# A change to a kernel

A Trainium2 kernel in raw Bass. Each change is traced through the code before it is run; then its result is given, and at the end why.

## The inputs

From the reference program:

~~~python
kernel_name = 'mk_conv_preact_d4_conv_nchw128_r4_27c86f'
~~~

The reference program's inputs, by name, type and shape:

~~~text
x: float32 [2, 32, 64, 64]
L0_conv_mean_table: float32 [16, 16, 32]
L0_conv_std_table: float32 [16, 16, 32]
L0_conv_weight: float32 [1, 32, 1, 1]
L0_conv_bias: float32 [1, 32, 1, 1]
L1_conv_gn_weight: float32 [32]
L1_conv_gn_bias: float32 [32]
L1_conv_w1: float32 [64, 32]
L1_conv_b1: float32 [64]
L1_conv_w2: float32 [32, 64]
L1_conv_b2: float32 [32]
L2_conv_ln_w: float32 [32]
L2_conv_ln_b: float32 [32]
L2_conv_W_in: float32 [128, 32]
L2_conv_conv_w: float32 [64, 4]
L2_conv_conv_b: float32 [64]
L2_conv_W_xproj: float32 [34, 64]
L2_conv_W_dt: float32 [64, 2]
L2_conv_b_dt: float32 [64]
L2_conv_A_log: float32 [64, 16]
L2_conv_D: float32 [64]
L2_conv_W_out: float32 [32, 64]
L3_conv_weight: float32 [32, 288]
L3_conv_offset_w: float32 [18, 32, 3, 3]
L3_conv_mask_w: float32 [9, 32, 3, 3]
~~~

## The kernel

This version passes the check below. Parts that the changes do not touch are left out, as marked.

~~~python
import concourse.bass as bass
import numpy as np
from concourse import mybir
from contextlib import ExitStack
F32 = mybir.dt.float32
BF16 = mybir.dt.bfloat16
U32 = mybir.dt.uint32
ALU = mybir.AluOpType
ACT = mybir.ActivationFunctionType
AX = mybir.AxisListType
P = 128
B, C, H, W = 2, 32, 64, 64
L = H * W
HALF = L // 2
BANK = 512
WP = W + 2
DI = 64
DS = 16
PAIRS = DS // 2
CHUNK = 1024
NCHUNK = L // CHUNK
# ... lines 22 to 29 left out
GROUPS = L // P
QUARTER = L // 4
GN_EPS = 1e-5
ROUND = 12582912.0
(M_IDENT, M_OWN, M_PRE, M_PAIR, M_CENTER, M_MEAN, M_LAP, M_DOWN, M_UPR, M_UP, M_UP0, M_PICKB) = range(12)
NMAT = 12
(V_W0, V_B0, V_GNW, V_GNB, V_B1, V_B2, V_LNW, V_LNB, V_CB, V_BDT, V_D) = range(11)
# ... lines 37 to 44 left out
W_CONV = W_INX + 128
W_INZ = W_CONV + 128
W_BC = W_INZ + 128
W_DTA = W_BC + 96
W_DTB = W_DTA + 64
W_OUT = W_DTB + 128
W_SUM = W_OUT + 32
W_OFF = W_SUM + 128
W_L3 = W_OFF + 3 * 32
NW = W_L3 + 4 * 32
# ... lines 55 to 66 left out
def build(nc, x, mats, vecs, wts, bic, anchors, base, sel, out):
    ctx = ExitStack()
    with ctx:
        def sb(name, shape, dt=F32):
            return ctx.enter_context(nc.sbuf_tensor(name, shape, dt))
        def sem(name):
            return ctx.enter_context(nc.semaphore(name))
        X = sb("X", [P, HALF])
        mat = sb("mat", [P, NMAT, P])
        vec = sb("vec", [P, NV])
        wt = sb("wt", [P, NW])
        PS = ctx.enter_context(nc.psum_tensor("PS", [P, 8, BANK], F32))
        def M(k, rows=slice(0, P), cols=slice(0, P)):
            return mat[rows, k, cols]
        def V(k, n=1, rows=slice(0, P)):
            return vec[rows, k:k + n]
        ident = M(M_IDENT)
        x_half = x.rearrange("b c (h y) w -> b h c (y w)", h=2)
        vchain = Chain(sem("dve_own"))
        def banks(first, n, rows=slice(0, P)):
            return PS[rows, first:first + n, :].rearrange("p b n -> p (b n)")
# ... lines 88 to 90 left out
        st6 = sb("st6", [P, 4, 6])
        mv = sb("mv", [P, 2])
        S2 = sb("S2", [P, 2])
        tot = sb("tot", [P, 4])
        var = sb("var", [P, 2])
        std = sb("std", [P, 2])
        rstd = sb("rstd", [P, 2])
        mrs = sb("mrs", [P, 2])
        nmrs = sb("nmrs", [P, 1])
# ... lines 100 to 114 left out
        with ExitStack() as stage:
            bicubic = stage.enter_context(nc.sbuf_tensor("bicubic", [P, HALF], F32))
# ... lines 117 to 119 left out
            t1 = stage.enter_context(nc.sbuf_tensor("t1", [P, HALF], F32))
            xb = stage.enter_context(nc.sbuf_tensor("xb", [P, HALF], F32))
# ... lines 122 to 127 left out
            with nc.Block() as block:
                @block.sync
                def _(sp):
# ... lines 131 to 136 left out
                    sp.dma_start(wt[:, :], wts).then_inc(rest_in, 16)
                    sp.wait_ge(rest_in, 32)
                @block.scalar
                def _(act):
# ... lines 141 to 147 left out
                    nc.scalar.activation(xb[:, :], X[:, :], ACT.Identity, bias=V(V_B0)).then_inc(xb_done, 1)
# ... lines 149 to 156 left out
                def _(pe):
                    pe.wait_ge(mat_in, 16)
                    pe.wait_ge(stats0, 1)
                    nc.tensor.matmul(PS[:, 0, 0:2], M(M_OWN), S2[:, :], start=True, stop=True)
                    nc.tensor.matmul(PS[:, 0, 2:4], M(M_PRE), S2[:, :], start=True, stop=True).then_inc(totals0, 1)
                    pe.wait_ge(d_ready, 1)
                    for s in range(2):
                        last = nc.tensor.transpose(PS[0:3, 1, s * P:s * P + P], D[:, s, :], ident)
# ... lines 165 to 174 left out
                def _(v):
# ... lines 176 to 191 left out
                    tell(v, nc.vector.tensor_scalar(pv[:, 0:1], pv[:, 0:1], var[:, 1:2], float(L) / (L - 1), ALU.mult, ALU.mult), sqrt0_go, 2)
# ... lines 193 to 195 left out
                    vchain(v, nc.vector.tensor_scalar(D[:, 0, :], V(V_M3, 3), pv[:, 2:3], None, ALU.mult))
                    vchain(v, nc.vector.tensor_scalar(D[:, 1, :], V(V_M3, 3), pv[:, 1:2], None, ALU.mult))
# ... lines 198 to 201 left out
                    for n in range(4):
# ... lines 203 to 206 left out
                        vchain(v, nc.vector.scalar_tensor_tensor(X[:, cols], t1[:, cols], V(V_W0), xb[:, cols], ALU.mult, ALU.add))
                        gn_bank_stats(v, n)
        with ExitStack() as stage:
            def tile(name, shape, dt=F32):
                return stage.enter_context(nc.sbuf_tensor(name, shape, dt))
            G = tile("G", [P, HALF])
# ... lines 213 to 237 left out
            enh = tile("enh", [P, HALF])
            hid = tile("hid", [P, 2, HALF])
# ... lines 240 to 255 left out
            with nc.Block() as block:
                @block.vector
                def _(v):
# ... lines 259 to 281 left out
                    vchain(v, nc.vector.tensor_tensor(gn2[:, 4:5], gn2[:, 4:5], V(V_GNW), ALU.mult))
                    vchain(v, nc.vector.tensor_tensor(gn2[:, 5:6], tot[:, 0:1], gn2[:, 4:5], ALU.mult))
                    tell(v, nc.vector.tensor_tensor(gn2[:, 5:6], V(V_GNB), gn2[:, 5:6], ALU.subtract), S["affine_ready"])
# ... lines 285 to 341 left out
                    vchain(v, nc.vector.tensor_tensor(cmp[:, :, :], banks(2, 2)[:, 0:TAPS * W].rearrange("p (k x) -> p k x", k=TAPS),
# ... lines 343 to 367 left out
                    for n in range(4):
                        v.wait_ge(S["f_psum"], n + 1)
                        vchain(v, nc.vector.scalar_tensor_tensor(X[:, n * BANK:(n + 1) * BANK], PS[:, n, :], V(V_B2),
# ... lines 371 to 373 left out
                def _(act):
# ... lines 375 to 378 left out
                    for k, sign in enumerate((1.0, -1.0)):
                        nc.scalar.activation(signs[:, k, :], ident, ACT.Copy, scale=sign).then_inc(S["signs_ready"], 1)
# ... lines 381 to 384 left out
                    for j, dst in enumerate((GD, GU)):
                        act.wait_ge(S["shift_done"], j + 1)
                        nc.scalar.activation(dst[:, :, :].rearrange("p x c -> p (x c)"), banks(0, 5)[:, 0:WP * C],
                                             ACT.Copy).then_inc(S["gd_ready"], 1)
                    act.wait_ge(S["affine_ready"], 1)
                    nc.scalar.activation(G[:, :], G[:, :], ACT.Identity, bias=gn2[:, 5:6], scale=gn2[:, 4:5]).then_inc(S["affine_done"], 1)
                    act.wait_ge(S["sim_ready"], 1)
                    nc.scalar.activation(wk[:, :, :], sim[:, :, :], ACT.Exp).then_inc(S["exp_done"], 1)
                    for m in range(8):
                        act.wait_ge(S["h_psum"], m + 1)
                        nc.scalar.activation(hid[:, m % 2, (m // 2) * BANK:(m // 2 + 1) * BANK], PS[:, 4 + m % 4, :],
                                             ACT.Relu, bias=V(V_B1)).then_inc(S["h_ready"], 1)
                @block.tensor
                def _(pe):
                    pe.wait_ge(S["stats1"], 1)
                    nc.tensor.matmul(PS[:, 0, 0:2], M(M_OWN), S2[:, :], start=True, stop=True).then_inc(S["totals1"], 1)
                    pe.wait_ge(S["gn_stats"], 1)
                    nc.tensor.matmul(PS[:, 7, 0:2], M(M_PAIR), gn2[:, 0:2], start=True, stop=True).then_inc(S["gn_totals"], 1)
                    pe.wait_ge(S["gr_ready"], 1)
                    flat = GR[:, :, :].rearrange("p x c -> p (x c)")
                    def shift_rows(k):
                        for n in range(5):
                            hi = min((n + 1) * BANK, WP * C)
                            last = nc.tensor.matmul(PS[:, n, 0:hi - n * BANK], M(k), flat[:, n * BANK:hi], start=True, stop=True)
# ... lines 409 to 411 left out
                    nc.tensor.matmul(PS[:, 6, 0:W], M(M_LAP), avg[:, 1:W + 1], start=True, stop=True).then_inc(S["lap_done"], 1)
# ... lines 413 to 415 left out
                    for dx in (-1, 0, 1):
                        o = PS[:, 5, (1 + dx) * W:(2 + dx) * W]
                        nc.tensor.matmul(o, M(M_UP), VD[:, 1 - dx, 1 + dx:1 + dx + W], start=True, stop=False)
                        last = nc.tensor.matmul(o, M(M_UP0), VD[:, 1 + dx, 1:W + 1], start=False, stop=True)
                    last.then_inc(S["dm_done"], 1)
                    pe.wait_ge(S["mm_ready"], 1)
                    nc.tensor.transpose(PS[0:2, 7, 0:P], mm[:, :], ident).then_inc(S["mmT_done"], 1)
                    pe.wait_ge(S["rn_ready"], 1)
                    nc.tensor.matmul(PS[:, 6, 0:WP], M(M_UPR), rn[:, 1, :], start=True, stop=True)
                    nc.tensor.matmul(PS[:, 6, WP:2 * WP], M(M_DOWN), rn[:, 1, :], start=True, stop=True).then_inc(S["rn_shift_done"], 1)
                    pe.wait_ge(S["mmT_ready"], 1)
                    nc.tensor.transpose(PS[0:2, 7, 0:2], mmT[:, :], M(M_IDENT, slice(0, 2), slice(0, 2))).then_inc(S["mmB_done"], 1)
                    pe.wait_ge(S["mmB_ready"], 1)
                    nc.tensor.matmul(PS[:, 7, 0:2], M(M_PICKB, slice(0, B)), mmB[:, :], start=True, stop=True).then_inc(S["rng_done"], 1)
# ... lines 430 to 446 left out
                    for t, slot in enumerate(order):
                        pe.wait_ge(S["prod_ready"], t + 1)
                        for n in range(4):
                            last = nc.tensor.matmul(PS[:, n, :], ident,
# ... lines 451 to 456 left out
                    def ffn_out(m):
                        n, r = m // 2, m % 2
                        pe.wait_ge(S["h_ready"], m + 1)
                        last = nc.tensor.matmul(PS[64 * r:64 * r + 64, n, :], wt[:, W_TWO:W_TWO + 64],
# ... lines 461 to 463 left out
                    for n in range(4):
                        pe.wait_ge(S["enh_ready"], n + 1)
                        for r in range(2):
                            m = 2 * n + r
                            if m >= 4:
                                pe.wait_ge(S["h_ready"], m - 3)
                            nc.tensor.matmul(PS[:, 4 + m % 4, :], wt[:, W_ONE + P * r:W_ONE + P * r + P],
                                             enh[:, n * BANK:(n + 1) * BANK], start=True, stop=True).then_inc(S["h_psum"], 1)
                        if n:
                            ffn_out(2 * n - 2)
                            ffn_out(2 * n - 1)
                    ffn_out(6)
                    ffn_out(7)
# ... lines 477 to 483 stand in the diff
        bdt20 = sb("bdt20", [P, 1])
        negA = sb("negA", [P, PAIRS])
        selb = sb("selb", [96, 2, PAIRS, P], BF16)
        g = sb("ln_g", [P, HALF])
        xn_in = [[sem(f"xn_in{b}{h}") for h in range(2)] for b in range(B)]
        def load_tokens(engine, b, h, shifts):
            q = 2 * b + h
            for j in shifts:
                first = h * HALF + 3 - j
                n = min(HALF, L - first)
                engine.dma_start(XN[32 * j:32 * j + 32, b, first:first + n], g[32 * q:32 * q + 32, 0:n]).then_inc(xn_in[b][h], 16)
        xn_part = [sem(f"xn_part{k}") for k in range(2)]
        def load_part(engine, k, shifts):
            for j in shifts:
                engine.dma_start(XN[32 * j:32 * j + 32, 0, k * CHUNK + 3 - j:(k + 1) * CHUNK + 3 - j],
                                 g[0:32, k * CHUNK:(k + 1) * CHUNK]).then_inc(xn_part[k], 16)
        scratch = sb("scratch", [P, 9 * CHUNK])
        def chunk_buffer(k, n=1):
            return scratch[:, k * CHUNK:(k + n) * CHUNK]
        sq = scratch[:, 0:HALF]
        selw = scratch[0:96, HALF:2 * HALF]
# ... lines 505 to 516 left out
        def norm_tensor(pe):
            nc.tensor.matmul(PS[0:DI, 7, 0:P], wt[0:2, W_DTA:W_DTA + DI], wt[0:2, W_DTB:W_DTB + P],
                             start=True, stop=True).then_inc(ln["dt_psum"], 1)
            pe.wait_ge(ln["stats"], 1)
            nc.tensor.matmul(PS[:, 0, 0:2], M(M_OWN), S2[:, :], start=True, stop=True).then_inc(ln["totals"], 1)
            def center(n):
                pe.wait_ge(ln["g_ready"], n + 1)
                nc.tensor.matmul(PS[:, n, :], M(M_CENTER), g[:, n * BANK:(n + 1) * BANK], start=True,
                                 stop=True).then_inc(ln["centered"], 1)
            def mean(n):
# ... lines 527 to 529 left out
                nc.tensor.matmul(PS[:, 4 + n, :], M(M_MEAN), sq_part(n), start=True, stop=True).then_inc(ln["var_done"], 1)
            center(0), center(1), mean(0), center(2), mean(1), center(3), mean(2), mean(3)
        def norm_scalar(act):
            nc.scalar.activation(negA[:, :], V(V_A, PAIRS), ACT.Exp).then_inc(ln["expA_done"], 1)
# ... lines 534 to 539 left out
            def inverse(n):
                act.wait_ge(ln["var_done"], n + 1)
                nc.scalar.activation(sq_part(n), PS[:, 4 + n, :], ACT.Ln, bias=V(V_EPS)).then_inc(ln["std_done"], 1)
                act.wait_ge(ln["std_done"], n + 1)
                nc.scalar.activation(sq_part(n), sq_part(n), ACT.Exp, scale=-0.5).then_inc(ln["rstd_done"], 1)
            def affine(n):
# ... lines 546 to 548 left out
                nc.scalar.activation(g[:, n * BANK:(n + 1) * BANK], sq_part(n), ACT.Identity, bias=V(V_LNB), scale=V(V_LNW)
# ... lines 550 to 554 left out
        def norm_vector(v):
            gn_partition_stats(v, banks_done=True).then_inc(ln["stats"], 1)
            v.wait_ge(ln["totals"], 1)
            vchain(v, nc.vector.tensor_copy(tot[:, 0:2], PS[:, 0, 0:2]))
            variance(v, 1, GN_EPS).then_inc(ln["sqrt_go"], 1)
            v.wait_ge(ln["sqrt_done"], 1)
            vchain(v, nc.vector.reciprocal(rstd[:, 0:1], std[:, 0:1]))
            vchain(v, nc.vector.scalar_tensor_tensor(nmrs[:, :], tot[:, 0:1], -1.0, rstd[:, 0:1], ALU.mult, ALU.mult))
            for n in range(4):
                cols = slice(n * BANK, (n + 1) * BANK)
                nc.vector.tensor_scalar(g[:, cols], X[:, cols], rstd[:, 0:1], nmrs[:, :], ALU.mult, ALU.add).then_inc(ln["g_ready"], 1)
            v.wait_ge(ln["g_ready"], 4)
            tell(v, nc.vector.memset(XN[0:96, :, 0:3], 0.0), ln["zeroed"])
            vchain(v, nc.vector.tensor_tensor(wx[:, :], wt[:, W_INX:W_INX + P], wt[:, W_CONV:W_CONV + P], ALU.mult))
            vchain(v, nc.vector.tensor_scalar(bdt20[:, :], V(V_BDT), 20.0, None, ALU.subtract))
            vchain(v, nc.vector.tensor_scalar(diagD[:, :], ident, V(V_D), None, ALU.mult))
            v.wait_ge(ln["expA_done"], 1)
            vchain(v, nc.vector.tensor_scalar(negA[:, :], negA[:, :], -1.0, None, ALU.mult))
            v.wait_ge(ln["dt_psum"], 1)
            vchain(v, nc.vector.memset(wdt[DI:P, :], 0.0))
            tell(v, nc.vector.tensor_copy(wdt[0:DI, :], PS[0:DI, 7, 0:P]), ln["w_done"])
            for n in range(4):
                v.wait_ge(ln["rstd_done"], n + 1)
                nc.vector.tensor_tensor(sq_part(n), PS[:, n, :], sq_part(n), ALU.mult).then_inc(ln["normed"], 1)
            v.wait_ge(ln["sel_in"], 16)
            vchain(v, nc.vector.tensor_copy(selb[:, :, :, :].rearrange("p a b c -> p (a b c)"), selw))
        dl = XN[:, 0, :]
        du = chunk_buffer(0)
# ... lines 583 to 586 left out
        dBC = chunk_buffer(6, 2).rearrange("p (s n) -> p s n", s=2)
        parts = sb("parts", [96, L], BF16)
        prime = sb("prime", [P, 16])
        carry = sb("carry", [P, PAIRS])
        pr = {n: sem("proj_" + n) for n in ("xc_psum", "z_psum", "u_done", "z_done", "dt_psum", "v_ready", "bc_psum",
                                            "hi_done", "r_read", "clamp_done", "exp_done", "log_done", "mid_done", "parts_ready", "delta_ready")}
        sc = {n: sem("scan_" + n) for n in ("b_psum", "c_psum", "b_used", "exp_done", "h_done", "hc_done", "y_done", "y_used",
# ... lines 594 to 601 left out
        G3_0 = sb("G3", [P, GLEN])
        G3s = [G3_0[0:96, :], UZ[0:96, 0:GLEN]]
        resids = [G3_0[:, 0:QUARTER], UZ[:, 0:QUARTER]]
        tabs = [t.rearrange("p (x k c) -> p x k c", k=4, c=C)
                for t in (chunk_buffer(0, 8), XN[:, :, :].rearrange("p b n -> p (b n)"))]
        temps = [XN[:, 0, :], scratch]
        tables = [nc.dram_tensor(f"corner_table_{b}", (L, 4 * C), F32, kind="Internal").ap() for b in range(B)]
        idx_all = sb("idx_all", [P, (B * GROUPS + SLOTS) * TAPS], U32)
        idx_slot = sb("idx_slot", [P, SLOTS, TAPS], U32)
        coef = sb("coef", [P, B * GROUPS, TAPS, 4])
        got = sb("got", [P, SLOTS, TAPS, 4, C])
        got_flat = got[:, :, :, :, :].rearrange("p s t k c -> p (s t k c)")
        log_tmps = [got_flat[:, 0:L], XN[:, 1, :]]
        Bs = [chunk_buffer(1), chunk_buffer(2)]
        dBu = [chunk_buffer(8), got_flat[:, L:L + CHUNK]]
        dus = [chunk_buffer(0), chunk_buffer(4)]
        prodg = sb("prodg", [P, TAPS, 4, C])
# ... lines 619 to 621 left out
        w3 = sb("w3", [P, TAPS, P])
        negy = sb("negy", [P, 1])
        knot = sb("knot", [P, SLOPES])
# ... lines 625 to 629 left out
        xn_flat = XN[:, :, :].rearrange("p b n -> p (b n)")
        ramps = [t.rearrange("p (j n) -> p j n", j=SLOPES)
                 for t in (scratch[:, 0:SLOPES * BANK], scratch[:, SLOPES * BANK:2 * SLOPES * BANK], xn_flat[:, 0:SLOPES * BANK])]
        hats = [UZ[:, 6144:6656]] + [xn_flat[:, 4608 + BANK * k:4608 + BANK * (k + 1)] for k in range(RING - 1)]
        picked = [xn_flat[:, 6144 + BANK * k:6144 + BANK * (k + 1)] for k in range(2)]
        loads = [UZ[:, 1024 + 1024 * k:1024 + 1024 * (k + 1)].rearrange("p (r n) -> p r n", r=2) for k in range(RING)]
        pick_rows = [UZ[:, 4096 + BANK * k:4096 + BANK * (k + 1)] for k in range(PICKS)]
        steps_odd = scratch[:, 8192:9216].rearrange("p (j b c) -> p j b c", j=8, c=C)
        fields_t = UZ[:, 5632:6656]
        fields = UZ[:, 6656:7680].rearrange("p (g k) -> p g k", k=C)
        steps = UZ[:, 6656:6656 + SLOPES * 4 * C].rearrange("p (j b c) -> p j b c", j=SLOPES, c=C)
        w3_rows = UZ[:, 7840:7840 + DENSE * C].rearrange("p (d o) -> p d o", o=C)
# ... lines 642 to 645 left out
        def next_coef(G, slot, n=TAPS):
            return nc.vector.tensor_copy(coef_bank(slot, n), coef[:, bass.ds(G, 1), 0:n, :].rearrange("p o t k -> p (o t k)"))
# ... lines 648 to 651 left out
        def group_gather(pool, b, G, slot, index):
            pool.wait_ge(l3["prod_done"], G + 1)
            pool.nop(nofuse=True)
            for tap in range(NEAR if b else TAPS):
                pool.indirect_dma_start(got[:, slot, tap, :, :].rearrange("p k c -> p (k c)"), None, tables[b],
                                        bass.IndirectOffsetOnAxis(ap=index[:, tap:tap + 1], axis=0)
                                        ).then_inc(gathered[slot], 16)
        def group_weigh(v, G, slot, arrived, n=TAPS):
            v.wait_ge(gathered[slot], arrived)
            v.nop(nofuse=True)
            nc.vector.tensor_copy(idx_slot[:, slot, :], idx_all[:, bass.ds((G + SLOTS) * TAPS, TAPS)])
# ... lines 663 to 678 left out
        def group_pixels(b, g):
            return resids[b][:, bass.ds(g * 32, 32)]
        def group_multiply(pe, b, G, g, slot):
# ... lines 682 to 684 left out
            nc.tensor.matmul(group_psum(slot), ident, group_pixels(b, g), start=True, stop=False)
# ... lines 686 to 716 left out
        def pair_multiply(pe, m):
            pe.wait_ge(l3["col_done"], GROUPS + 2 * m + 2)
            pe.wait_ge(l3["o_read"], 2 * m + 34)
            nc.tensor.matmul(pair_psum(m), ident, pair_pixels(m), start=True, stop=False)
# ... lines 721 to 742 left out
        def vector_turn(v, G):
            if G >= GROUPS:
                pair_weigh(v, G)
            else:
                group_weigh(v, G, G % SLOTS, landed(G), near(G))
        def nothing(k):
            pass
        def project_delta(v, b, c):
            cols = bass.ds(c * CHUNK, CHUNK)
# ... lines 752 to 773 stand in the diff
                    pe.wait_ge(pr["v_ready"], 4 * b + c)
                for n in range(2):
                    last = nc.tensor.matmul(PS[:, 4 + n, :], wdt[:, :], u[:, (2 * c + n) * BANK:(2 * c + n + 1) * BANK],
                                            start=True, stop=True)
# ... lines 778 to 795 stand in the diff
            b_and_c(2)
            between(2)
            b_and_c(3)
            between(3)
        def softplus_exp(act, c):
            cols = slice(c * CHUNK, (c + 1) * CHUNK)
            act.wait_ge(pr["clamp_done"], c + 1)
            nc.scalar.activation(log_tmps[0][:, cols], log_tmps[0][:, cols], ACT.Exp).then_inc(pr["exp_done"], 1)
        def softplus_log(act, c):
            cols = slice(c * CHUNK, (c + 1) * CHUNK)
            act.wait_ge(pr["exp_done"], c + 1)
            nc.scalar.activation(log_tmps[0][:, cols], log_tmps[0][:, cols], ACT.Ln, bias=1.0).then_inc(pr["log_done"], 1)
        def project_first_tensor(pe):
            def u_bank(n):
                if n in (0, 2):
                    pe.wait_ge(xn_part[n // 2], 16 * 4)
                elif n == 4:
                    pe.wait_ge(xn_in[0][1], 16 * 4)
                if n >= 2:
# ... lines 815 to 825 stand in the diff
                    pe.wait_ge(pr["v_ready"], c)
                for n in range(2):
                    last = nc.tensor.matmul(PS[:, 4 + n, :], wdt[:, :], u[:, (2 * c + n) * BANK:(2 * c + n + 1) * BANK],
                                            start=True, stop=True)
                last.then_inc(pr["dt_psum"], 1)
            def b_and_c(c):
                if c:
                    pe.wait_ge(pr["r_read"], c)
                for n in range(2):
                    last = nc.tensor.matmul(PS[0:96, 2 + n, :], wt[:, W_BC:W_BC + 96],
                                            u[:, (2 * c + n) * BANK:(2 * c + n + 1) * BANK], start=True, stop=True)
                last.then_inc(pr["bc_psum"], 1)
            for c in range(NCHUNK):
                u_bank(2 * c), u_bank(2 * c + 1)
                if c:
                    b_and_c(c - 1)
# ... lines 842 to 848 stand in the diff
            pe.wait_ge(pr["parts_ready"], 3)
            broadcast(pe, 0, 1, 0, 0, (sc["b_used"], 2))
            broadcast(pe, 0, 0, 1, 2, (pr["r_read"], 4))
            broadcast(pe, 0, 2, 0, 0, (sc["b_used"], 3))
            pe.wait_ge(pr["parts_ready"], 4)
        def project_first_scalar(act):
# ... lines 855 to 863 stand in the diff
            def middle(c):
                act.wait_ge(pr["r_read"], c + 1)
                nc.scalar.activation(parts[0:DI, c * CHUNK:(c + 1) * CHUNK], resid(c)[0:DI, :], ACT.Copy).then_inc(pr["mid_done"], 1)
            for c in range(NCHUNK):
# ... lines 868 to 874 stand in the diff
            softplus_exp(act, 0), softplus_log(act, 0)
            middle(2)
            copy_b(act, 0)
            high(3)
            softplus_exp(act, 1), softplus_log(act, 1)
            middle(3)
        def project_first_vector(v):
            def preactivation(c):
                cols = slice(c * CHUNK, (c + 1) * CHUNK)
                v.wait_ge(pr["dt_psum"], c + 1)
                nc.vector.tensor_scalar(log_tmps[0][:, cols], banks(4, 2), V(V_BDT), 20.0, ALU.add, ALU.min).then_inc(pr["clamp_done"], 1)
                nc.vector.tensor_scalar(dl[:, cols], banks(4, 2), bdt20[:, :], 0.0, ALU.add, ALU.max).then_inc(pr["v_ready"], 1)
            def left(c):
# ... lines 888 to 890 left out
                    v.wait_ge(pr["parts_ready"], c - 1)
                nc.vector.tensor_tensor(resid(c)[0:DI, :], banks(2, 2, slice(0, DI)), parts[0:DI, c * CHUNK:(c + 1) * CHUNK],
                                        ALU.subtract).then_inc(pr["r_read"], 1)
            def low(c):
                part = parts[0:32, c * CHUNK:(c + 1) * CHUNK]
                v.wait_ge(pr["mid_done"], c + 1)
                nc.vector.tensor_tensor(part, resid(c)[0:32, :], part, ALU.subtract).then_inc(pr["parts_ready"], 1)
            preactivation(0), left(0), preactivation(1), low(0), left(1), preactivation(2), low(1), left(2)
            project_delta(v, 0, 0)
# ... lines 900 to 912 stand in the diff
                                     ACT.Copy).then_inc(pr["hi_done"], 1)
            def middle(c):
                act.wait_ge(pr["r_read"], 4 * b + c + 1)
                nc.scalar.activation(parts[0:DI, c * CHUNK:(c + 1) * CHUNK], resid(c)[0:DI, :], ACT.Copy).then_inc(pr["mid_done"], 1)
            def exp(c):
                act.wait_ge(pr["clamp_done"], 4 * b + c + 1)
                cols = slice(c * CHUNK, (c + 1) * CHUNK)
                nc.scalar.activation(log_tmps[b][:, cols], log_tmps[b][:, cols], ACT.Exp).then_inc(pr["exp_done"], 1)
            def log(c):
# ... lines 922 to 932 stand in the diff
            middle(0), high(2), exp(3), middle(1), log(0)
            between(2)
            high(3), middle(2), log(1), log(2), middle(3), log(3)
            between(3)
        def project_vector(v, b, between=nothing):
            def preactivation(c):
                cols = slice(c * CHUNK, (c + 1) * CHUNK)
                v.wait_ge(pr["dt_psum"], 4 * b + c + 1)
                if b == 1 and c == 0:
                    v.wait_ge(l3["table_in"], 32)
                nc.vector.tensor_scalar(log_tmps[b][:, cols], banks(4, 2), V(V_BDT), 20.0, ALU.add, ALU.min).then_inc(pr["clamp_done"], 1)
                nc.vector.tensor_scalar(dl[:, cols], banks(4, 2), bdt20[:, :], 0.0, ALU.add, ALU.max).then_inc(pr["v_ready"], 1)
            def left(c):
# ... lines 946 to 949 left out
                nc.vector.tensor_tensor(resid(c)[0:DI, :], banks(2 * (c % 2), 2, slice(0, DI)),
                                        parts[0:DI, c * CHUNK:(c + 1) * CHUNK], ALU.subtract).then_inc(pr["r_read"], 1)
            def low(c):
                rows = parts[0:32, c * CHUNK:(c + 1) * CHUNK]
# ... lines 954 to 968 left out
            between(3)
        def broadcast(pe, i, j, which, first, waited):
            i, j = i + j // PAIRS, j % PAIRS
            if waited:
                pe.wait_ge(*waited)
            for n in range(2):
                last = nc.tensor.matmul(PS[:, first + n, :], selb[:, which, j, :],
                                        parts[:, bass.ds(i * CHUNK + n * BANK, BANK)], start=True, stop=True)
            last.then_inc(sc["c_psum" if which else "b_psum"], 1)
# ... lines 978 to 989 stand in the diff
            for j in range(PAIRS):
                s = c * PAIRS + j
                if j in TURN_AFTER:
                    between(TURN_AFTER.index(j))
                broadcast(pe, i, j, 1, 2, (sc["hc_done"], s + 1))
                if j:
                    add_states(pe, c, j - 1)
                else:
                    start_y(pe, i, c)
# ... lines 999 to 1001 left out
        def scan_scalar(act, i, c, between=nothing):
            act.wait_ge(pr["delta_ready"], c + 1)
            for j in range(PAIRS):
                s = c * PAIRS + j
                act.wait_ge(sc["h_done"], s + 1)
                act.nop(nofuse=True)
                nc.scalar.activation(dA[:, j % 2, :], dl[:, bass.ds(i * CHUNK, CHUNK)], ACT.Exp,
                                     scale=negA[:, j:j + 1]).then_inc(sc["exp_done"], 1)
                if j in TURN_AFTER:
# ... lines 1011 to 1017 stand in the diff
            v.wait_ge(pr["log_done"], c + 1)
            tell(v, nc.vector.tensor_tensor(dl[:, tok], dl[:, tok], log_tmps[1][:, tok], ALU.add), pr["delta_ready"], c + 1)
            vchain(v, nc.vector.tensor_tensor(du, dl[:, tok], u[:, tok], ALU.mult))
            for j in range(PAIRS):
                s = c * PAIRS + j
                v.wait_ge(sc["b_psum"], s + 1)
                tell(v, nc.vector.tensor_tensor(banks(0, 2), du, banks(0, 2), ALU.mult), sc["b_used"], s + 2)
                v.wait_ge(sc["exp_done"], s + 1)
                v.wait_ge(sc["hc_done"], s + 1)
                tell(v, nc.vector.tensor_tensor_scan(hs, dA[:, j % 2, :], banks(0, 2), carry[:, j:j + 1], ALU.mult, ALU.add),
                     sc["h_done"], s + 3)
                nc.vector.tensor_copy(carry[:, j:j + 1], hs[:, CHUNK - 1:CHUNK])
                v.wait_ge(sc["c_psum"], s + 1)
                v.wait_ge(sc["y_done"], s + 1)
# ... lines 1032 to 1038 stand in the diff
                s = c * PAIRS + j
                if s + 1 < LAST:
                    broadcast(pe, c, j + 1, 1, 2, (sc["hc_done"], s + 2))
                if s + 3 < LAST:
                    broadcast(pe, c, j + 3, 0, 0, (sc["b_used"], s + 4))
                if j == 0:
                    start_y(pe, c, c)
                add_states(pe, c, j)
                if c == NCHUNK - 1 and j in (5, 6):
                    output_first(pe, j - 5)
        def copy_b(act, s):
            act.wait_ge(sc["dbu_done"], s + 1)
            act.wait_ge(sc["b_psum"], s + 1)
            nc.scalar.activation(Bs[s % 2], banks(0, 2), ACT.Copy).then_inc(sc["b_used"], 1)
        def helped_scalar(act, c):
            act.wait_ge(pr["delta_ready"], c + 1)
            for j in range(PAIRS):
                s = c * PAIRS + j
                act.wait_ge(sc["h_done"], s + 2)
                nc.scalar.activation(banks(6, 2), dl[:, c * CHUNK:(c + 1) * CHUNK], ACT.Exp,
# ... lines 1059 to 1065 left out
        def helped_gpsimd(pool, c):
            pool.wait_ge(sc["du_done"], c + 1)
            for j in range(PAIRS):
# ... lines 1069 to 1072 left out
                if c + 1 < NCHUNK:
                    cols = slice((c + 1) * CHUNK, (c + 2) * CHUNK)
# ... lines 1075 to 1081 left out
        def helped_du(v, c):
# ... lines 1083 to 1085 left out
            nc.vector.tensor_tensor(dus[c % 2], dl[:, c * CHUNK:(c + 1) * CHUNK], u[:, c * CHUNK:(c + 1) * CHUNK],
                                    ALU.mult).then_inc(sc["du_done"], 1)
        def helped_vector(v, c):
            for j in range(PAIRS):
                s = c * PAIRS + j
                v.wait_ge(sc["dbu_done"], s + 3)
                v.wait_ge(sc["exp_done"], s + 1)
                v.wait_ge(sc["hc_done"], s + 1)
                tell(v, nc.vector.tensor_tensor_scan(hs, banks(6, 2), dBu[j % 2], carry[:, j:j + 1], ALU.mult, ALU.add),
# ... lines 1095 to 1111 stand in the diff
            pe.wait_ge(sc["b_used"], LAST + 1)
            pe.wait_ge(sc["y_used"], NCHUNK)
            for h in range(2):
                output_half(pe, 0, h, n)
        def output_tensor(pe, b):
            pe.wait_ge(sc["hc_done"], LAST * (b + 1) + 1)
            for n in range(2 - 2 * b, 4):
                output_half(pe, b, 0, n)
            for n in range(2 - 2 * b, 4):
                if n == 2:
                    pe.wait_ge(sc["y_used"], NCHUNK * (b + 1) + 1)
# ... lines 1123 to 1130 left out
        def prepare(b):
# ... lines 1132 to 1136 left out
            g4 = temp(0, HALF)
            bases, yx, corner0 = (temp(HALF + 2 * n * k, 2 * n).rearrange("p (g k) -> p g k", k=2 * TAPS) for k in range(3))
            msk = temp(HALF + 6 * n, n).rearrange("p (g k) -> p g k", k=TAPS)
            om = scratch[:, 8 * CHUNK:9 * CHUNK].rearrange("p (g k) -> p g k", k=32)
            hat = temp(0, 4 * n).rearrange("p (r g k) -> p r g k", r=2, k=2 * TAPS)
            cm = temp(4 * n, 2 * n).rearrange("p (r g k) -> p r g k", r=2, k=TAPS)
            def load_image(engine, h):
                for j in range(3):
                    first = W + h * HALF - (j - 1)
                    engine.dma_start(G3[32 * j:32 * j + 32, first:first + HALF],
# ... lines 1147 to 1164 left out
            def tensor(pe, between=nothing):
                pe.wait_ge(l3["stats"], b + 1)
                nc.tensor.matmul(PS[rows, 0, 0:2], M(M_OWN, rows, rows), S2[rows, :], start=True, stop=True).then_inc(l3["totals"], 1)
                for n in range(4):
                    pe.wait_ge(l3["corner_ready"], 4 * b + n + 1)
                    nc.tensor.matmul(PS[rows, n, :], M(M_DOWN, rows, rows), tab[rows, 16 * n:16 * n + 16, 0, :],
# ... lines 1171 to 1173 left out
                for n in range(2):
                    for q in range(4):
                        for dy in range(3):
                            first = q * QUARTER + n * BANK + dy * W
                            last = nc.tensor.matmul(PS[32 * q:32 * q + 32, 4 + n, :], wt[0:96, W_OFF + 32 * dy:W_OFF + 32 * dy + 32],
# ... lines 1179 to 1270 left out
        def dense_fields(v):
            n = GROUPS * TAPS
            pair = scratch[:, HALF + 2 * n:HALF + 4 * n].rearrange("p (g k) -> p g k", k=2 * TAPS)
            y, x = (pair[:, :, 2 * NEAR + s::2] for s in range(2))
            msk = scratch[:, HALF + 6 * n:HALF + 7 * n].rearrange("p (g k) -> p g k", k=TAPS)[:, :, NEAR:]
# ... lines 1276 to 1321 left out
        def dense_scalar(act, n):
# ... lines 1323 to 1326 left out
            elif n == 1:
# ... lines 1328 to 1332 left out
            nc.scalar.activation(hats[k], loads[k][:, 0, :], ACT.Abs, bias=negy[:, 0:1]).then_inc(de["ramps"], 1)
            nc.scalar.activation(ramps[k][:, 0, :], loads[k][:, 1, :], ACT.Relu, bias=knot[:, 0:1]).then_inc(de["ramps"], 1)
            act.wait_ge(de["ramps"], (SLOPES + 2) * n + 1)
            nc.scalar.activation(hats[k], hats[k], ACT.Relu, bias=1.0, scale=-1.0).then_inc(de["ramps"], 1)
            for j in range(1, SLOPES):
                rows = up if j == SLOPES - 1 else slice(0, P)
                nc.scalar.activation(ramps[k][rows, j, :], loads[k][rows, 1, :], ACT.Relu, bias=knot[rows, j:j + 1]).then_inc(de["ramps"], 1)
# ... lines 1340 to 1394 left out
        with nc.Block() as block:
            @block.sync
            def _(sp):
# ... lines 1398 to 1403 left out
                for q in range(4):
                    own = slice(32 * q, 32 * q + 32)
                    for odd in range(2):
                        sp.dma_start(w3[own, odd:6:2, own], source[64 * odd:64 * odd + 32, 0:3, :]).then_inc(l3["w3_in"], 16)
                    for t in range(3):
                        sp.dma_start(w3[own, 6 + t, own], source[32 * t:32 * t + 32, 3, :]).then_inc(l3["w3_in"], 16)
# ... lines 1410 to 1452 left out
            def _(pe):
# ... lines 1454 to 1470 left out
                for G in range(IN_PREPARE + 3, B * GROUPS + 1):
                    if G <= GROUPS:
                        tensor_turn(pe, G)
                    elif G % 2 == 0:
# ... lines 1475 to 1488 left out
            def _(act):
# ... lines 1490 to 1499 left out
                for G in range(IN_PREPARE + 3, B * GROUPS + 1):
                    if G <= GROUPS:
                        scalar_turn(act, G)
                    elif G % 2 == 0:
# ... lines 1504 to 1508 left out
            def _(v):
                norm_vector(v)
                nc.vector.memset(idx_all[:, GROUPS * TAPS:], 0)
                for k, (signal, n) in enumerate((
                        (sc["h_done"], 2), (sc["hc_done"], 1), (sc["y_done"], 2), (sc["y_used"], 1), (sc["b_used"], 1),
# ... lines 1514 to 1522 left out
                for k in range(2):
                    v.wait_ge(xn_part[k], 16 * 4)
                for b, h in ((0, 1), (1, 0), (1, 1)):
                    v.wait_ge(xn_in[b][h], 16 * 4)
# ... lines 1527 to 1552 left out
def _square_constants():
    m = np.zeros((NMAT, P, P), np.float32)
    i = np.arange(P)
    m[M_IDENT] = np.eye(P)
# ... lines 1557 to 1562 left out
    m[M_CENTER] = m[M_IDENT] - m[M_MEAN]
# ... lines 1564 to 1582 left out
    at = np.abs((src - i0)[:, None] - np.arange(-1, 3).astype(f)[None, :])
# ... lines 1584 to 1591 left out
def _bicubic_rows():
    wy = _bicubic_weights(3 * H, 4)[H // 2:H // 2 + H]
    wx = _bicubic_weights(3 * W, 4)[W // 2:W // 2 + W]
    k = (wy.T[:, None, :, None] * wx.T[None, :, None, :]).reshape(16, L)
    replaced = (5 + 1 - 4) * 4 + (6 + 1 - 5)
    rows = np.zeros((64, HALF), np.float32)
    for h in range(2):
        part = k[:, h * HALF:(h + 1) * HALF]
# ... lines 1600 to 1612 left out
def _selectors():
    s = np.zeros((96, 2, PAIRS, 2, DI), np.float32)
# ... lines 1615 to 1620 left out
def kernel(**inputs):
# ... lines 1622 to 1626 left out
    for col, v in ((V_W0, rep(a["L0_conv_weight"], 4)), (V_B0, rep(a["L0_conv_bias"], 4)),
# ... lines 1628 to 1630 left out
                   (V_CB, rep(a["L2_conv_conv_b"], 2)), (V_BDT, rep(a["L2_conv_b_dt"], 2)),
                   (V_D, rep(a["L2_conv_D"], 2))):
        vecs[:, col] = v
    vecs[:, V_A:V_A + PAIRS] = a["L2_conv_A_log"].reshape(DI, PAIRS, 2).transpose(2, 0, 1).reshape(P, PAIRS)
# ... lines 1635 to 1638 left out
    for q in range(4):
        r = q % 2
        first = W_ONE + 128 * (q // 2) + 64 * r
        w[32 * q:32 * q + 32, first:first + 64] = a["L1_conv_w1"].T
    for q in range(2):
        w[64 * q:64 * q + 64, W_TWO + 32 * q:W_TWO + 32 * q + 32] = a["L1_conv_w2"].T
    for j in range(4):
        for d in range(2):
            w[32 * j:32 * j + 32, W_INX + 64 * d:W_INX + 64 * d + 64] = a["L2_conv_W_in"][:DI].T
            w[32 * j:32 * j + 32, W_CONV + 64 * d:W_CONV + 64 * d + 64] = a["L2_conv_conv_w"][:, j]
    for d in range(2):
        w[96:128, W_INZ + 64 * d:W_INZ + 64 * d + 64] = a["L2_conv_W_in"][DI:].T
    for part in range(3):
        w[0:64, W_BC + 32 * part:W_BC + 32 * part + 32] = a["L2_conv_W_xproj"][2:].T
    w[0:2, W_DTA:W_DTA + 64] = a["L2_conv_W_xproj"][0:2]
    for d in range(2):
# ... lines 1655 to 1661 stand in the diff
    l3 = a["L3_conv_weight"].reshape(C, C, TAPS).transpose(2, 1, 0)
    for r in range(3):
        w[:, W_L3 + C * r:W_L3 + C * r + C] = np.repeat(l3[2 * r:2 * r + 2, None], 2, axis=1).reshape(P, C)
    w[0:96, W_L3 + 3 * C:W_L3 + 4 * C] = l3[6:9].reshape(96, C)
    anchors = np.zeros((32, 2, C), np.float32)
    for s, name in enumerate(("L0_conv_mean_table", "L0_conv_std_table")):
        for h in range(2):
            anchors[16 * h:16 * h + 16, s] = a[name][3:7, 4:8].reshape(16, C)
    arrays = {"x": np.ascontiguousarray(a["x"]), "mats": _square_constants(), "vecs": vecs, "wts": w,
# ... lines 1671 to 1677 left out
~~~

## The check

Each version is built for the chip and then run in the instruction-level simulator with its race detector on. The run must end, and the outputs must be finite and agree with the reference within bounds. A version can fail by a data race, a semaphore race, a deadlock, NaN or inf, wrong values, a read of memory that it has not written, or a refusal by the build. The simulator fills memory that was never written with NaN and refuses most reads of bytes that still belong to an earlier tile.

## Change 1, to the kernel above

~~~diff
--- before.py
+++ after.py
@@ -477,7 +477,7 @@
         XN = sb("XN", [P, B, L])
         UZ = sb("UZ", [P, 2 * L])
         u = UZ[:, 0:L]
-        zy = UZ[:, L:2 * L]
+        zy = UZ[:, L:L + HALF]
         wx = sb("wx", [P, P])
         wdt = sb("wdt", [P, P])
         diagD = sb("diagD", [P, P])
@@ -752,22 +752,28 @@
             v.wait_ge(pr["v_ready"], c + (4 * b + 1))
             v.wait_ge(pr["log_done"], c + (4 * b + 1))
             nc.vector.tensor_tensor(dl[:, cols], dl[:, cols], log_tmps[b][:, cols], ALU.add).then_inc(pr["delta_ready"], 1)
+        def z_chunk(pe, b, c, bank):
+            for n in range(2):
+                own = slice(64 * n, 64 * n + 64)
+                last = nc.tensor.matmul(PS[own, bank, :], wt[96:P, W_INZ:W_INZ + DI],
+                                        XN[96:P, b, (2 * c + n) * BANK:(2 * c + n + 1) * BANK], start=True, stop=True)
+            last.then_inc(pr["z_psum"], 1)
         def project_tensor(pe, b, between=nothing):
             if b == 1:
                 pe.wait_ge(l3["below_in"], 4)
                 pe.wait_ge(l3["below_ready"], 4)
                 pe.wait_ge(l3["mask_in"], 1)
-            def tokens(n):
-                cols = slice(n * BANK, (n + 1) * BANK)
-                if b == 0 and n in (0, 2):
-                    pe.wait_ge(xn_part[n // 2], 16 * 4)
-                elif n % 4 == 0:
-                    pe.wait_ge(xn_in[b][n // 4], 16 * 4)
-                if n >= 2:
-                    pe.wait_ge(pr["z_done"], 8 * b + n - 1)
-                nc.tensor.matmul(PS[:, n % 2, :], wx[:, :], XN[:, b, cols], start=True, stop=True).then_inc(pr["xc_psum"], 1)
-                nc.tensor.matmul(PS[:, 2 + n % 2, :], wt[:, W_INZ:W_INZ + P], XN[:, b, cols],
-                                 start=True, stop=True).then_inc(pr["z_psum"], 1)
+            def tokens(c):
+                if c % 2 == 0:
+                    pe.wait_ge(xn_in[b][c // 2], 16 * 4)
+                for n in (2 * c, 2 * c + 1):
+                    if n >= 2:
+                        pe.wait_ge(pr["u_done"], 8 * b + n - 1)
+                    nc.tensor.matmul(PS[:, n % 2, :], wx[:, :], XN[:, b, n * BANK:(n + 1) * BANK],
+                                     start=True, stop=True).then_inc(pr["xc_psum"], 1)
+                if c >= 2:
+                    pe.wait_ge(pr["z_done"], 4 * b + c - 1)
+                z_chunk(pe, b, c, 2 + c % 2)
             def delta(c):
                 pe.wait_ge(pr["u_done"], 8 * b + 2 * c + 2)
                 if c:
@@ -778,18 +784,17 @@
                 last.then_inc(pr["dt_psum"], 1)
             def b_and_c(c):
                 if c == 0:
-                    pe.wait_ge(pr["z_done"], 8 * b + 8)
+                    pe.wait_ge(pr["z_done"], 4 * b + 4)
                 if c >= 2:
                     pe.wait_ge(pr["r_read"], 4 * b + c - 1)
                 for n in range(2):
                     last = nc.tensor.matmul(PS[0:96, 2 * (c % 2) + n, :], wt[:, W_BC:W_BC + 96],
                                             u[:, (2 * c + n) * BANK:(2 * c + n + 1) * BANK], start=True, stop=True)
                 last.then_inc(pr["bc_psum"], 1)
-            for n in range(4):
-                tokens(n)
+            tokens(0), tokens(1)
             delta(0)
             between(0)
-            tokens(4), tokens(5), delta(1), tokens(6), tokens(7), delta(2)
+            tokens(2), delta(1), tokens(3), delta(2)
             b_and_c(0), b_and_c(1)
             delta(3)
             between(1)
@@ -815,11 +820,10 @@
                     pe.wait_ge(pr["u_done"], n - 1)
                 nc.tensor.matmul(PS[:, n % 2, :], wx[:, :], XN[:, 0, n * BANK:(n + 1) * BANK],
                                  start=True, stop=True).then_inc(pr["xc_psum"], 1)
-            def z_bank(n):
-                if n >= 2:
-                    pe.wait_ge(pr["z_done"], n - 1)
-                nc.tensor.matmul(PS[:, 6 + n % 2, :], wt[:, W_INZ:W_INZ + P], XN[:, 0, n * BANK:(n + 1) * BANK],
-                                 start=True, stop=True).then_inc(pr["z_psum"], 1)
+            def z_bank(c):
+                if c >= 2:
+                    pe.wait_ge(pr["z_done"], c - 1)
+                z_chunk(pe, 0, c, 6 + c % 2)
             def delta(c):
                 pe.wait_ge(pr["u_done"], 2 * c + 2)
                 if c:
@@ -842,7 +846,7 @@
                 if c == NCHUNK - 1:
                     pe.wait_ge(pr["parts_ready"], 1)
                     broadcast(pe, 0, 0, 0, 0, (pr["u_done"], 8))
-                z_bank(2 * c), z_bank(2 * c + 1)
+                z_bank(c)
                 if c == NCHUNK - 1:
                     b_and_c(c)
                 delta(c)
@@ -855,9 +859,9 @@
             def silu_u(n):
                 act.wait_ge(pr["xc_psum"], n + 1)
                 nc.scalar.activation(u[:, n * BANK:(n + 1) * BANK], PS[:, n % 2, :], ACT.Silu, bias=V(V_CB)).then_inc(pr["u_done"], 1)
-            def silu_z(n):
-                act.wait_ge(pr["z_psum"], n + 1)
-                nc.scalar.activation(zy[:, n * BANK:(n + 1) * BANK], PS[:, 6 + n % 2, :], ACT.Silu).then_inc(pr["z_done"], 1)
+            def silu_z(c):
+                act.wait_ge(pr["z_psum"], c + 1)
+                nc.scalar.activation(zy[:, c * BANK:(c + 1) * BANK], PS[:, 6 + c % 2, :], ACT.Silu).then_inc(pr["z_done"], 1)
             def high(c):
                 act.wait_ge(pr["bc_psum"], c + 1)
                 nc.scalar.activation(parts[:, c * CHUNK:(c + 1) * CHUNK], banks(2, 2, slice(0, 96)), ACT.Copy).then_inc(pr["hi_done"], 1)
@@ -868,7 +872,7 @@
                 silu_u(2 * c), silu_u(2 * c + 1)
                 if c:
                     high(c - 1)
-                silu_z(2 * c), silu_z(2 * c + 1)
+                silu_z(c)
                 if 0 < c < NCHUNK - 1:
                     middle(c - 1)
             nc.scalar.preload_act_table_set("natural_log_exp_and_others")
@@ -900,13 +904,13 @@
             helped_du(v, 0)
             left(3), low(2), preactivation(3), low(3)
         def project_scalar(act, b, between=nothing):
-            def gated(n):
-                k = 8 * b + n
-                cols = slice(n * BANK, (n + 1) * BANK)
-                act.wait_ge(pr["xc_psum"], k + 1)
-                nc.scalar.activation(u[:, cols], PS[:, n % 2, :], ACT.Silu, bias=V(V_CB)).then_inc(pr["u_done"], 1)
-                act.wait_ge(pr["z_psum"], k + 1)
-                nc.scalar.activation(zy[:, cols], PS[:, 2 + n % 2, :], ACT.Silu).then_inc(pr["z_done"], 1)
+            def gated(c):
+                for n in (2 * c, 2 * c + 1):
+                    act.wait_ge(pr["xc_psum"], 8 * b + n + 1)
+                    nc.scalar.activation(u[:, n * BANK:(n + 1) * BANK], PS[:, n % 2, :], ACT.Silu, bias=V(V_CB)
+                                         ).then_inc(pr["u_done"], 1)
+                act.wait_ge(pr["z_psum"], 4 * b + c + 1)
+                nc.scalar.activation(zy[:, c * BANK:(c + 1) * BANK], PS[:, 2 + c % 2, :], ACT.Silu).then_inc(pr["z_done"], 1)
             def high(c):
                 act.wait_ge(pr["bc_psum"], 4 * b + c + 1)
                 nc.scalar.activation(parts[:, c * CHUNK:(c + 1) * CHUNK], banks(2 * (c % 2), 2, slice(0, 96)),
@@ -922,11 +926,9 @@
                 act.wait_ge(pr["exp_done"], 4 * b + c + 1)
                 cols = slice(c * CHUNK, (c + 1) * CHUNK)
                 nc.scalar.activation(log_tmps[b][:, cols], log_tmps[b][:, cols], ACT.Ln, bias=1.0).then_inc(pr["log_done"], 1)
-            for n in range(4):
-                gated(n)
+            gated(0), gated(1)
             between(0)
-            for n in range(4, 8):
-                gated(n)
+            gated(2), gated(3)
             nc.scalar.preload_act_table_set("natural_log_exp_and_others")
             exp(0), exp(1), high(0), exp(2), high(1)
             between(1)
@@ -978,12 +980,12 @@
         def start_y(pe, i, c):
             pe.wait_ge(sc["y_used"], c + 1)
             for n in range(2):
-                nc.tensor.matmul(PS[:, 4 + n, :], diagD[:, :], u[:, bass.ds(i * CHUNK + n * BANK, BANK)],
+                nc.tensor.matmul(PS[64 * n:64 * n + 64, 4, :], diagD[:, 0:DI], u[:, bass.ds(i * CHUNK + n * BANK, BANK)],
                                  start=True, stop=False)
         def add_states(pe, c, j):
             pe.wait_ge(sc["hc_done"], c * PAIRS + (j + 2))
             for n in range(2):
-                last = nc.tensor.matmul(PS[:, 4 + n, :], wt[:, W_SUM:W_SUM + P], dBC[:, j % 2, n * BANK:(n + 1) * BANK],
+                last = nc.tensor.matmul(PS[64 * n:64 * n + 64, 4, :], wt[:, W_SUM:W_SUM + DI], dBC[:, j % 2, n * BANK:(n + 1) * BANK],
                                         start=False, stop=(j == PAIRS - 1))
             last.then_inc(sc["y_done"], 1)
         def scan_tensor(pe, i, c, between=nothing, ends=False):
@@ -1011,7 +1013,7 @@
                     between(TURN_AFTER.index(j))
         def gate(v, tok, c):
             v.wait_ge(sc["y_done"], c * PAIRS + (PAIRS + 2))
-            nc.vector.tensor_tensor(zy[:, tok], banks(4, 2), zy[:, tok], ALU.mult).then_inc(sc["y_used"], 1)
+            nc.vector.tensor_tensor(zy[:, tok], PS[:, 4, :], zy[:, tok], ALU.mult).then_inc(sc["y_used"], 1)
         def scan_vector(v, i, c, between=nothing):
             tok = bass.ds(i * CHUNK, CHUNK)
             v.wait_ge(pr["v_ready"], c + 1)
@@ -1032,7 +1034,7 @@
                 nc.vector.tensor_tensor(dBC[:, j % 2, :], hs, banks(2, 2), ALU.mult).then_inc(sc["hc_done"], 1)
                 if j in TURN_AFTER:
                     between(TURN_AFTER.index(j))
-            gate(v, tok, c)
+            gate(v, bass.ds(i * BANK, BANK), c)
         LAST = NCHUNK * PAIRS
         def helped_tensor(pe, c):
             for j in range(PAIRS):
@@ -1095,17 +1097,17 @@
                      sc["h_done"], s + 3)
                 nc.vector.tensor_copy(carry[:, j:j + 1], hs[:, CHUNK - 1:CHUNK])
                 if j == 0 and c:
-                    gate(v, slice((c - 1) * CHUNK, c * CHUNK), c - 1)
+                    gate(v, slice((c - 1) * BANK, c * BANK), c - 1)
                 v.wait_ge(sc["c_psum"], s + 1)
                 v.wait_ge(sc["y_done"], s + 1)
                 nc.vector.tensor_tensor(dBC[:, j % 2, :], hs, banks(2, 2), ALU.mult).then_inc(sc["hc_done"], 1)
             if c == NCHUNK - 1:
                 output_vector(v, 0, (0, 1))
-                gate(v, slice(c * CHUNK, (c + 1) * CHUNK), c)
+                gate(v, slice(c * BANK, (c + 1) * BANK), c)
         def output_half(pe, b, h, n):
-            q = 2 * b + h
-            last = nc.tensor.matmul(PS[32 * q:32 * q + 32, n, :], wt[:, W_OUT:W_OUT + C],
-                                    zy[:, h * HALF + n * BANK:h * HALF + (n + 1) * BANK], start=True, stop=True)
+            q, c, own = 2 * b + h, 2 * h + n // 2, slice(64 * (n % 2), 64 * (n % 2) + 64)
+            last = nc.tensor.matmul(PS[32 * q:32 * q + 32, n, :], wt[own, W_OUT:W_OUT + C],
+                                    zy[own, c * BANK:(c + 1) * BANK], start=True, stop=True)
             if h == 1:
                 last.then_inc(sc["o_psum"], 1)
         def output_first(pe, n):
@@ -1655,7 +1657,7 @@
         w[0:2, W_DTB + 64 * d:W_DTB + 64 * d + 64] = a["L2_conv_W_dt"].T
         for m in range(2):
             w[64 * d:64 * d + 64, W_SUM + 64 * m:W_SUM + 64 * m + 64] = np.eye(DI)
-    w[0:64, W_OUT:W_OUT + 32] = a["L2_conv_W_out"].T
+    w[0:64, W_OUT:W_OUT + 32] = w[64:128, W_OUT:W_OUT + 32] = a["L2_conv_W_out"].T
     taps = np.concatenate([a["L3_conv_offset_w"], a["L3_conv_mask_w"]], axis=0)
     for dy in range(3):
         w[0:96, W_OFF + 32 * dy:W_OFF + 32 * dy + 27] = taps[:, :, dy].transpose(2, 1, 0).reshape(96, 27)
~~~

### Trace

1. Hunks in order.
 - `zy` shrinks to `UZ[:, L:L + HALF]`, 2048 columns.
 - New `z_chunk` writes one bank in two 64-partition halves; `project_tensor`'s `tokens` goes per chunk (xc in banks 0/1, z in banks 2/3) and waits on `u_done`, `z_done` and `xn_in`.
 - `b_and_c(0)` waits `z_done` at `4 * b + 4`.
 - `z_bank(c)` uses bank 6 + c%2; `silu_z(c)` and `gated(c)` write `zy` by chunk.
 - `start_y` and `add_states` use bank 4 only, in halves, with 64 weight columns.
 - `gate` reads `PS[:, 4, :]` and a 512-column `zy` slice at all three calls.
 - `output_half` takes K=64 operands at partition 0 or 64.
 - `W_OUT` is also filled in host rows 64:128.

2. Layout of `zy`: do writers and readers agree? `z_chunk` puts bank 2c+n of the tokens at partitions 64n, and `silu_z` stores them at columns 512c. Chunk 3 ends at 2048, which is HALF. `start_y` and `add_states` put columns n*512 of chunk c at partitions 64n of bank 4. `output_half` takes token h*2048 + n*512: c = 2h + n//2, half n%2. For h=1, n=3 that is chunk 3, partitions 64:128, i.e. token 3*1024+512 = 3584 = 2048+1536. The three agree.

3. Are the reduced weights right? `diagD` is `ident` scaled, so `diagD[:, 0:DI]` has D on rows 0:64 and zero on 64:128. The result is D*u on 64 rows, once. `W_SUM` holds `np.eye(DI)` in every 64x64 block, so its first 64 columns add both state halves. `W_INZ` is filled only in rows 96:128, twice across columns, so K=32 with `W_INZ:W_INZ + DI` loses nothing. XN rows 96:128 are shift j=3, whose first column is h*HALF, unshifted. `W_OUT` rows 64:128 now hold the same matrix, which the n%2=1 half needs. The values are preserved.

4. Operand legality. `z_chunk` has both operands at partition 96 with K=32, and outputs at 0 and 64 with M=64. The Trainium skill's TensorE page allows tile starts of 0/32/64/96. `output_half` starts both operands at 64*(n%2) with K=64, and the output at 32q. Each output is 512 fp32, one bank. `gate` has one PSUM input and one SBUF input, both starting at partition 0. All are legal.

5. Does the second `start=True` in bank 4 destroy the first half's group? `start_y` opens 0:64, then 64:128, and `add_states` later accumulates in both. The PSUM page says the clear covers the bank times the quadrants written. Rows 0:64 are quadrants 0 and 1; rows 64:128 are 2 and 3. The groups are independent, and each half's first write is a start.

6. Do different row tiles hit one bank and quadrant at once? Both `z_chunk` matmuls share row tile 96 and write different quadrants. In `output_half`, bank n always uses row tile 64*(n%2), so a bank sees one tile; h=0 and h=1 also go to different quadrants. Neighbours on those banks, `wx` and `selb` with K=128 and 96, occupy the rows those tiles use, so they are not disjoint row tiles running beside them. `norm_tensor`'s small K=2 write to bank 7 lies far earlier: `mean(3)` and the ACT read of bank 7 stand between.

7. First projection, z counts. `z_bank(0)` and `z_bank(1)` do not wait on `z_done`; `z_bank(2)` waits for 1 (bank 6 read by `silu_z(0)`); `z_bank(3)` waits for 2 (bank 7). `silu_z(c)` waits `z_psum` c+1, raised once per chunk on the second matmul; TensorE matmuls complete in program order, so both halves have landed. Is the XN input ready? `u_bank(0)`, `u_bank(2)` and `u_bank(4)` wait for the parts and the second half before each z. Bank 6 is first written at the same point as before, and bank 7 only after `xn_part[1]`, later than before, so the reads by `inverse` gain distance.

8. Can the first loop deadlock? PE at c=3: `u_bank(6)`, `u_bank(7)`, `b_and_c(2)`, a broadcast on `u_done` 8, then `z_bank(3)`. ACT at c=3: `silu_u(6)`, `silu_u(7)`, `high(2)`, `silu_z(3)`. None of ACT's earlier steps needs `z_bank(3)`, and `u_done` 8 comes from `silu_u(7)`. The broadcast's `parts_ready` 1 needs `middle(0)`, which ACT runs at c=1. No cycle.

9. Second batch, b=1, counts. The first pass leaves `z_done` and `z_psum` at 4, and `xc_psum` and `u_done` at 8. `tokens(0)` issues xc 0 and 1, then z in bank 2. `tokens(1)`: n=2 waits `u_done` 9, n=3 waits 10; z goes in bank 3. `tokens(2)`: n=4 waits 11, z waits `z_done` 5 (chunk 0 read from bank 2). `tokens(3)`: n=7 waits 14, z waits 6. ACT `gated(c)` waits `xc_psum` 8+n+1 and `z_psum` 4+c+1. The waits and increments interleave without a cycle. `between(0)` stands after two chunks on both sides.

10. Old `tokens` waited on `z_done`, which also covered u; is bank 0/1 still guarded? n waits `u_done` 8b+n-1, exactly the increment of bank n-2. `b_and_c(0)` overwrites banks 0 and 1 after `z_done` 8; that increment follows `gated(3)`'s two u reads on ACT, strict FIFO by the Trainium skill's PSUM page. `b_and_c(1)` overwrites banks 2 and 3 after both z reads. Closed.

11. `tokens` dropped the `xn_part` branch for b=0. Would a call with b=0 hang on `xn_in[0][0]`? `project_first_tensor` handles b=0, and the vector queue waits only for `xn_in` (0,1), (1,0), (1,1). The calls themselves are left out; nothing printed calls `project_tensor` with 0.

12. Output timing. `output_first` with n=0,1 waits `y_used` 4: one priming plus gates 0, 1, 2. It reads chunks 0 (h=0) and 2 (h=1), both gated. `output_tensor(b=0)` covers n=2,3: chunk 1, then chunk 3 after `y_used` 5. For b=1, `hc_done` 65 comes after gate 2 on the vector queue, so chunks 0 to 2 are ready; the n==2 wait of 9 covers chunk 3.

13. Do other UZ tenants meet `zy` in new places? Columns 6144 and up are freed. `G3s[1]` spans 0:GLEN, `fields_t` spans 5632:6656 (now chunk 3) and `pick_rows` starts at 4096. Batch 1's image loading follows `o_psum`-type results, which are raised on h=1 after all h=0 reads; `fields_t` belongs to later work on that image. The exact waits are left out, and no printed line shows an overlap in time.

14. PSUM bank 4: `start_y` waits `y_used` c+1, so gate c-1 has read the bank; `gate` waits `y_done` c*8+10, and the two primings plus 8(c+1) match. `last` in `add_states` is the second half, so the increment covers both. Before the first chunk, bank 4's `preactivation(3)` precedes `low(3)`, on whose `parts_ready` 4 PE waits.

15. Nothing found fails. The riskiest new access is the two open groups in bank 4, closed by `PS[64 * n:64 * n + 64, 4, :]` keeping to disjoint quadrants; next is the reused `zy` columns, whose later tenants are partly unseen. The forecast is a pass.

Verdict before the run: it passes the check (chance of passing: 82 in 100).

### Result

The version was refused by the build.

~~~text
AssertionError: matmul with a register-addressed operand needs every operand at partition 0; out starts at partition 64
  line 1454, in build: @block.tensor
  line 1468, in _: scan_tensor(pe, i, i + NCHUNK, lambda k: tensor_turn_in_loop(
  line 1000, in scan_tensor: start_y(pe, i, c)
  line 983, in start_y: nc.tensor.matmul(PS[64 * n:64 * n + 64, 4, :], diagD[:, 0:DI], u[:, bass.ds(i * CHUNK + n * BANK, BANK)],
~~~

## Trying a fix

The message refuses a matmul whose operands include a register-addressed one unless every operand starts at partition 0; the 64 is where `out` starts. `scan_tensor` passes the loop register `i` to `start_y`, so `u[:, bass.ds(i * CHUNK + n * BANK, BANK)]` is register-addressed. At n=0 `64 * n` is 0 and legal; at n=1 the changed output `PS[64 * n:64 * n + 64, 4, :]` starts at 64. With the loop register `i` kept in the address, the repair must give `start_y` outputs at partition 0 and still put half n of `y` on rows 64n for the folded `zy`. `diagD` and `W_SUM` hold both 64-column copies, so full-height results in banks 4 and 5 contain those rows; `gate` can take rows 0:64 of bank 4 and 64:128 of bank 5. `add_states` must continue the same groups. Printed `z_chunk` and `output_half` take chunk numbers and need no mending if, as is likely, their callers pass constants.

~~~diff
--- before.py
+++ after.py
@@ -981,10 +981,10 @@
             pe.wait_ge(sc["y_used"], c + 1)
             for n in range(2):
-                nc.tensor.matmul(PS[64 * n:64 * n + 64, 4, :], diagD[:, 0:DI], u[:, bass.ds(i * CHUNK + n * BANK, BANK)],
+                nc.tensor.matmul(PS[:, 4 + n, :], diagD[:, :], u[:, bass.ds(i * CHUNK + n * BANK, BANK)],
                                  start=True, stop=False)
         def add_states(pe, c, j):
             pe.wait_ge(sc["hc_done"], c * PAIRS + (j + 2))
             for n in range(2):
-                last = nc.tensor.matmul(PS[64 * n:64 * n + 64, 4, :], wt[:, W_SUM:W_SUM + DI], dBC[:, j % 2, n * BANK:(n + 1) * BANK],
+                last = nc.tensor.matmul(PS[:, 4 + n, :], wt[:, W_SUM:W_SUM + P], dBC[:, j % 2, n * BANK:(n + 1) * BANK],
                                         start=False, stop=(j == PAIRS - 1))
             last.then_inc(sc["y_done"], 1)
@@ -1014,5 +1014,8 @@
         def gate(v, tok, c):
             v.wait_ge(sc["y_done"], c * PAIRS + (PAIRS + 2))
-            nc.vector.tensor_tensor(zy[:, tok], PS[:, 4, :], zy[:, tok], ALU.mult).then_inc(sc["y_used"], 1)
+            for n in range(2):
+                own = slice(64 * n, 64 * n + 64)
+                last = nc.vector.tensor_tensor(zy[own, tok], PS[own, 4 + n, :], zy[own, tok], ALU.mult)
+            last.then_inc(sc["y_used"], 1)
         def scan_vector(v, i, c, between=nothing):
             tok = bass.ds(i * CHUNK, CHUNK)
~~~

Both register-addressed matmuls now have all operands at partition 0, and banks 4 and 5 are used as in the passing kernel. `gate` still raises `y_used` once, on its second instruction, behind the first in the Vector queue, so every count stands. New risks are a register-addressed `zy` slice starting at partition 64 on the Vector engine, and reuse of `zy` columns by tenants partly left out, which the build refusal would have hidden. Both weigh moderately. Chance of passing: 80 in 100.

The patched version passed the check.

The pass confirms that the build accepts the outputs at partition 0 and the split `gate`; the three edits ran together, so none is proven alone, and the patched version was not run on a chip. The patch cures the fault for the check but gives up bank 4 alone and adds a second `gate` instruction. `diagD` does not hold "both 64-column copies": it is one diagonal, and `wx` duplicates `u`.

## Why change 1 failed

The rule that decides comes from the build's message: one register-addressed operand binds every operand of that matmul, itself included, to partition 0. Before the change these lines were protected by their output `PS[:, 4 + n, :]`, which started there on both trips. `add_states` reads `dBC[:, j % 2, n * BANK:(n + 1) * BANK]`, which holds no `bass.ds`, so the rule never bound it.

On a chip. The build refuses this version, so no program exists and nothing reaches a chip.

The trace in hindsight. Step 4 went wrong. It closed "All are legal" after checking `z_chunk`, `output_half` and `gate`, and left out the two matmuls of `start_y`. Steps 3 and 5 did visit `start_y`, but only for its weights and the `start=True` clear. It was assumed that the allowed tile starts 0/32/64/96 settle legality whatever the addressing.

Step 6 says K=128 and K=96 neighbours occupy the rows of the new tiles. In `project_tensor` the `wx` matmul with K=128 is issued before each `z_chunk`. In `project_first_tensor` the `selb` matmuls do stand directly before `z_bank(3)`, but they write banks 0 and 1 and `z_bank(3)` writes bank 7. No fault follows from either.

To carry over. When a change moves a matmul's output or operand off partition 0, look in the same instruction for an address that comes from a loop register, such as a `bass.ds` on one; the builder refuses that pair even where the start partition is a legal tile position. A Python integer in its place, as in `start_y(pe, c, c)` of `helped_tensor`, puts no register in the address.
